# A change to a kernel

A Trainium2 kernel in raw Bass. Each change is traced through the code before it is run; then its result is given, and at the end why.

## The inputs

From the reference program:

~~~python
kernel_name = 'mk_decoder_preln_d4_seqx_r8_c445e1'
~~~

The reference program's inputs, by name, type and shape:

~~~text
x: float32 [32, 56, 128]
ctx_1024: float32 [32, 1500, 128]
mask_Bx1x1xS2_ff0: float32 [32, 1, 1, 1500]
L0_attn_key: float32 [2, 256, 128]
L0_attn_value: float32 [2, 256, 128]
L0_attn_in_proj_weight: float32 [384, 128]
L0_attn_out_proj_weight: float32 [128, 128]
L0_xattn_ln_m_w: float32 [128]
L0_xattn_ln_m_b: float32 [128]
L0_xattn_ln_l_w: float32 [128]
L0_xattn_ln_l_b: float32 [128]
L0_xattn_Wq: float32 [128, 512]
L0_xattn_Wkv: float32 [128, 1024]
L0_xattn_Wout: float32 [512, 128]
L0_ffn_Wr: float32 [8, 128]
L0_ffn_W1: float32 [8, 128, 512]
L0_ffn_b1: float32 [8, 512]
L0_ffn_Wo: float32 [512, 128]
L0_ffn_bo: float32 [128]
L0_ffn_gamma: float32 [128]
L0_ffn_beta: float32 [128]
L1_attn_time_maa_x: float32 [128]
L1_attn_time_maa_w: float32 [128]
L1_attn_time_maa_k: float32 [128]
L1_attn_time_maa_v: float32 [128]
L1_attn_time_maa_r: float32 [128]
L1_attn_time_maa_g: float32 [128]
L1_attn_time_maa_w1: float32 [128, 160]
L1_attn_time_maa_w2: float32 [5, 32, 128]
L1_attn_time_decay: float32 [128]
L1_attn_time_decay_w1: float32 [128, 64]
L1_attn_time_decay_w2: float32 [64, 128]
L1_attn_time_faaaa: float32 [2, 64]
L1_attn_Wr: float32 [128, 128]
L1_attn_Wk: float32 [128, 128]
L1_attn_Wv: float32 [128, 128]
L1_attn_Wg: float32 [128, 128]
L1_attn_Wo: float32 [128, 128]
L1_attn_ln_w: float32 [128]
L1_attn_ln_b: float32 [128]
L1_xattn_Wq: float32 [128, 128]
L1_xattn_bq: float32 [128]
L1_xattn_Wkv: float32 [128, 256]
L1_xattn_bkv: float32 [256]
L1_xattn_Wp: float32 [128, 128]
L1_xattn_bp: float32 [128]
L1_ffn_centroids: float32 [8, 128]
L1_ffn_ln_g: float32 [8, 128]
L1_ffn_ln_b: float32 [8, 128]
L1_ffn_w1: float32 [8, 128, 512]
L1_ffn_b1: float32 [8, 512]
L1_ffn_w2: float32 [8, 512, 128]
L1_ffn_b2: float32 [8, 128]
L2_attn_W_dt: float32 [128, 128]
L2_attn_b_dt: float32 [128]
L2_attn_W_B: float32 [16, 128]
L2_attn_W_C: float32 [16, 128]
L2_attn_A_log: float32 [128, 16]
L2_attn_D: float32 [128]
L2_xattn_w_cq: float32 [128]
L2_xattn_b_cq: float32 []
L2_xattn_w_c: float32 [128]
L2_xattn_b_c: float32 []
L2_xattn_w_q: float32 [128]
L2_xattn_b_q: float32 []
L2_xattn_W_l: float32 [128, 512]
L2_xattn_b_l: float32 [128]
L2_ffn_ln1_weight: float32 [128]
L2_ffn_ln1_bias: float32 [128]
L2_ffn_ln2_weight: float32 [128]
L2_ffn_ln2_bias: float32 [128]
L2_ffn_qkv_weight: float32 [192, 128]
L2_ffn_proj_weight: float32 [128, 128]
L2_ffn_router_weight: float32 [8, 128]
L2_ffn_moe_w1: float32 [8, 128, 256]
L2_ffn_moe_w2: float32 [8, 256, 128]
L3_attn_norm_scale: float32 [128]
L3_attn_wq: float32 [128, 16, 64]
L3_attn_wk: float32 [128, 16, 64]
L3_attn_wv: float32 [128, 16, 64]
L3_attn_w_out: float32 [16, 64, 128]
L3_attn_b_out: float32 [128]
L3_xattn_W: float32 [128, 256]
L3_xattn_b: float32 [128]
L3_ffn_w_gate: float32 [128, 16]
L3_ffn_w_noise: float32 [128, 16]
L3_ffn_W1: float32 [16, 128, 256]
L3_ffn_b1: float32 [16, 256]
L3_ffn_W2: float32 [16, 256, 128]
L3_ffn_b2: float32 [16, 128]
~~~

## The kernel

This version passes the check below. Parts that the changes do not touch are left out, as marked.

~~~python
from contextlib import ExitStack, contextmanager
import numpy as np
import concourse.bass as bass
from concourse import mybir
F32 = mybir.dt.float32
ALU = mybir.AluOpType
ACT = mybir.ActivationFunctionType
AX = mybir.AxisListType
BATCH, SEQ, D = 32, 56, 128
PAIRS = BATCH // 2
PT = 2 * SEQ
TOK = BATCH * SEQ
GROUP = 4
GT = GROUP * PT
CTX, TILES = 1500, 12
TP = CTX // TILES
BANKC = 4 * TP
# ... lines 18 to 24 left out
        def sb(label, shape):
            return es.enter_context(nc.sbuf_tensor(f"{name}_{label}", shape, F32))
# ... lines 27 to 31 left out
def bc(ap, shape):
    return ap.to_broadcast(shape)
# ... lines 34 to 38 left out
def normalise(nc, g, name, rounds, gain=None, shift=None):
    x, h_n, h_t, sq, ident, half = g["x"], g["h_n"], g["h_t"], g["sq"], g["ident"], g["half"]
    full = [PT, PAIRS, D]
    with stage(nc, name, "loaded summed mean centred squared sumsq var rstd normed turned copied") as (s, sb, ps):
        sums, mean, ssq, var, rstd = (sb(f"s{k}", [PT, PAIRS]) for k in range(5))
        aff = sb("affine", [D, 2])
        turn = ps("turn", [D, 4, 512])
        with nc.Block() as block:
# ... lines 47 to 53 left out
            def _(v):
                for k, (kind, eps) in enumerate(rounds):
# ... lines 56 to 64 left out
                        v.tensor_tensor(h_n[:], src[:], bc(mean[:, :, None], full), ALU.subtract).then_inc(s["centred"], 1)
# ... lines 66 to 69 left out
                    v.tensor_scalar(var[:], ssq[:], 1.0 / D, eps, ALU.mult, ALU.add).then_inc(s["var"], 1)
                    v.wait_ge(s["rstd"], n)
                    v.tensor_tensor(h_n[:], src[:], bc(rstd[:, :, None], full), ALU.mult).then_inc(s["normed"], 1)
            @block.gpsimd
            def _(pool):
                for k in range(len(rounds)):
                    pool.wait_ge(s["var"], k + 1)
                    pool.tensor_tensor(rstd[:], var[:], half[0:PT, 0:PAIRS], ALU.pow).then_inc(s["rstd"], 1)
            @block.scalar
            def _(act):
                centred = 0
                for k, (kind, eps) in enumerate(rounds):
                    if kind == "layer":
                        centred += 1
                        act.wait_ge(s["centred"], centred)
# ... lines 85 to 93 left out
                for b in range(4):
                    act.wait_ge(s["turned"], b + 1)
                    act.activation(h_t[:, b * GT:(b + 1) * GT], turn[:, b, 0:GT], ACT.Identity,
                                   scale=aff[:, 0:1] if gain is not None else 1.0,
                                   bias=aff[:, 1:2] if shift is not None else 0.0).then_inc(s["copied"], 1)
# ... lines 99 to 105 left out
HEADS = 16
# ... lines 107 to 118 left out
def softmax_vector(v, s, n, R, scores, mask, pr, mx, ls, rl):
# ... lines 120 to 124 left out
    v.tensor_reduce(mx, pr, AX.X, ALU.max).then_inc(s["rowmax"], 1)
    v.wait_ge(s["rowmax"], n)
    v.tensor_tensor(pr, pr, bc(mx[:, :, None], full), ALU.subtract).then_inc(s["shifted"], 1)
    v.wait_ge(s["probs"], n)
    v.tensor_reduce(ls, pr, AX.X, ALU.add).then_inc(s["rowsum"], 1)
    v.wait_ge(s["rowsum"], n)
    v.reciprocal(rl, ls).then_inc(s["inverse"], 1)
def turn_probs(pe, s, n, R, scores, pr, ident):
    pe.wait_ge(s["probs"], n)
    for h in range(HEADS):
        mm = pe.transpose(scores[0:R, h // 4, (h % 4) * R:(h % 4 + 1) * R], pr[:, h, :], ident[0:R, 0:R])
    mm.then_inc(s["turned"], 1)
def narrow_attention(nc, g, name, R, count, src, mask, scale, wqkv, wo_add, order=None):
    ident, h_t, x = g["ident"], g["h_t"], g["x"]
    last = "o_copied" if order else "done"
    names = ("loaded projected evacuated staged_q staged_k staged_h v_ready v_copied scores masked rowmax shifted "
             "probs rowsum inverse turned pt_act pt_vec pv o_ready o_turned o_copied out_ready done out2 added")
    with stage(nc, name, names) as (s, sb, ps):
# ... lines 143 to 145 left out
        pr = sb("pr", [R, HEADS, R]); pt = sb("pt", [R, HEADS, R]); on = sb("on", [R, D]); ot = sb("ot", [D, R])
        mx = sb("mx", [R, HEADS]); ls = sb("ls", [R, HEADS]); rl = sb("rl", [R, HEADS])
        o_t = sb("o_t", [D, TOK]) if order else None
        scores = ps("scores", [D, 4, 512]); pv = ps("pv", [D, 512]); mi = ps("mi", [D, 3, 512])
        with nc.Block() as block:
# ... lines 151 to 155 left out
            def _(pe):
# ... lines 157 to 164 left out
                with pe.Fori(0, count) as i:
# ... lines 166 to 176 left out
                    mm.then_inc(s["pv"], 1)
                    wait(pe, s, n, "o_ready")
                    pe.transpose(mi[:, 1, 0:R], on[:], ident[0:R, 0:R]).then_inc(s["o_turned"], 1)
# ... lines 180 to 182 left out
                if order:
                    pe.wait_ge(s["o_copied"], count)
                    for t in range(PAIRS):
# ... lines 186 to 189 left out
            def _(act):
                for b in range(8):
                    act.wait_ge(s["projected"], b + 1)
                    dst = (q_t if b < 4 else k_t)[:, (b % 4) * GT:(b % 4 + 1) * GT]
                    act.activation(dst, scores[:, b % 4, 0:GT], ACT.Copy, scale=scale if b < 4 else 1.0)\
# ... lines 195 to 197 left out
                with act.Fori(0, count) as i:
                    n = i + 1
                    act.wait_ge(s[last], i)
                    act.activation(src.fixed(hs), src.part(h_t, i), ACT.Copy).then_inc(s["staged_h"], 1)
                    act.activation(src.fixed(qs), src.part(q_t, i), ACT.Copy).then_inc(s["staged_q"], 1)
                    wait(act, s, n, "v_ready")
                    act.activation(vs[:], mi[0:R, 0, 0:D], ACT.Copy).then_inc(s["v_copied"], 1)
                    wait(act, s, n, "shifted")
                    act.activation(pr[:], pr[:], ACT.Exp).then_inc(s["probs"], 1)
                    wait(act, s, n, "turned")
                    act.activation(pt[:, 0:8, :].rearrange("k (a b) q -> k a (b q)", a=2), scores[0:R, 0:2, 0:4 * R], ACT.Copy)\
                        .then_inc(s["pt_act"], 1)
                    wait(act, s, n, "o_turned")
                    if order:
                        act.activation(order(o_t, i), mi[:, 1, 0:R].rearrange("d (b t) -> d b t", t=BATCH), ACT.Copy)\
                            .then_inc(s["o_copied"], 1)
                    else:
                        act.activation(ot[:], mi[:, 1, 0:R], ACT.Copy).then_inc(s["o_copied"], 1)
            @block.vector
            def _(v):
                v.wait_ge(s["evacuated"], 8)
                v.wait_ge(s["loaded"], 64)
                with v.Fori(0, count) as i:
                    n = i + 1
                    v.wait_ge(s[last], i)
                    v.tensor_tensor(src.heads(kb), src.all_heads(k_t, i), src.mask(hm), ALU.mult).then_inc(s["staged_k"], 1)
                    softmax_vector(v, s, n, R, scores, mk, pr[:], mx[:], ls[:], rl[:])
                    wait(v, s, n, "turned")
                    v.tensor_copy(pt[:, 8:16, :].rearrange("k (a b) q -> k a (b q)", a=2), scores[0:R, 2:4, 0:4 * R])\
                        .then_inc(s["pt_vec"], 1)
                    wait(v, s, n, "pv", "inverse")
                    v.tensor_tensor(on.rearrange("q (h e) -> q h e", h=HEADS), pv[0:R, 0:D].rearrange("q (h e) -> q h e", h=HEADS),
                                    bc(rl[:, :, None], [R, HEADS, 8]), ALU.mult).then_inc(s["o_ready"], 1)
# ... lines 231 to 237 left out
def l0_attention(nc, g, a):
    normalise(nc, g, "n0", [("layer", 1e-5)])
    narrow_attention(nc, g, "a0", PT, PAIRS, PairTokens, g["consts"]["causal_mask"], 8 ** -0.5,
                     a["L0_attn_in_proj_weight"], a["L0_attn_out_proj_weight"])
def rounds(eng, body):
    body(0)
    with eng.Fori(1, PAIRS - 1) as i:
        body(i)
    body(PAIRS - 1)
def l0_cross(nc, g, a):
    normalise(nc, g, "n1", [("layer", 1e-5), ("layer", 1e-5)], a["L0_xattn_ln_l_w"], a["L0_xattn_ln_l_b"])
    ident, ones, x, h_t, half = g["ident"], g["ones"], g["x"], g["h_t"], g["half"]
    QH, C, S = 8, 4, SEQ
    names = ("loaded negb heads heads_copied q_made q_act q_vec ctx0 ctx1 stats mv var rstd centred z_ready "
             "lat_ready q_ready turned freed0 freed1 scores max_ctx max_lat negmax probs sums inverse diag pl pv ol_copied mixed "
             "o_norm o_ready out_ready done")
    with stage(nc, "x0", names) as (s, sb, ps):
# ... lines 255 to 286 stand in the diff
                for dst, drm in ((wqt[:], a["L0_xattn_wq_t"]), (wkt[:], a["L0_xattn_wk_t"]), (wv[:], a["L0_xattn_wv"]), (wout[:], a["L0_xattn_wout"]),
                                 (ab[:, 0:1], a["L0_xattn_ln_m_w"]), (ab[:, 1:2], a["L0_xattn_ln_m_b"])):
                    sp.dma_start(dst, drm).then_inc(s["loaded"], 16)
                def body(i):
                    for j in range(2):
                        if not (isinstance(i, int) and i == 0):
                            sp.wait_ge(s["centred"], cnt(i, j, 1, -1))
                        sp.dma_start(cx[j][:], a["ctx"][bass.ds(i * 2 + j, 1), :, :, :].rearrange("o p t d -> (o p) t d")).then_inc(s[f"ctx{j}"], 16)
                rounds(sp, body)
            @block.tensor
            def _(pe):
                pe.wait_ge(s["loaded"], 96)
                for h in range(QH):
                    mm = pe.matmul(sc[:, h // 4, (h % 4) * D:(h % 4 + 1) * D], wqt[:, h, :], wkt[:, h, :], start=True, stop=True)
                mm.then_inc(s["heads"], 1)
                pe.wait_ge(s["heads_copied"], 1)
                for k in range(4 * QH):
                    if k >= 2:
                        pe.wait_ge(s["q_act" if k % 2 == 0 else "q_vec"], k // 2)
                    pe.matmul(sc[:, k % 2, 0:GT], mh[:, k // 4, :], h_t[:, (k % 4) * GT:(k % 4 + 1) * GT], start=True, stop=True)\
                        .then_inc(s["q_made"], 1)
# ... lines 308 to 332 stand in the diff
                    return mm
                def front(i, j, b):
                    def turn_context(bank):
                        for t in range(4):
                            mm = pe.transpose(bank[:, t * TP:(t + 1) * TP], z[j][:, 4 * b + t, :], ident[0:TP, 0:TP])
                        return mm
                    def latents(bank):
                        pe.transpose(bank[0:S, C * S:C * S + D], lt[j][:], ident[:])
                        for c in range(C):
                            mm = pe.matmul(bank[0:PT, c * S:(c + 1) * S], ql[j][:, 2 * c:2 * c + 2, :], lt[j][:], start=True, stop=True)
                        if j == 1 and not (isinstance(i, int) and i == 0):
                            mm = pair_out(i - 1, bank)
                        return mm
                    if b == 0:
                        pe.wait_ge(s["z_ready"], cnt(i, j, 1, 1))
                    if b < 3:
                        group(*front_group(i, j, b), turn_context)
                    else:
# ... lines 351 to 357 stand in the diff
                    elif not (isinstance(i, int) and i == 0 and j == 0):
                        if c == 0:
# ... lines 360 to 365 stand in the diff
                        if turned is not None and b < 2:
                            turned(b)
                    mm.then_inc(s["scores"], 1)
                def body(i):
                    for j in range(2):
                        first = isinstance(i, int) and i == 0 and j == 0
                        last = isinstance(i, int) and i == PAIRS - 1 and j == 1
                        before = (i, 0) if j else (i - 1, 1)
                        after = after_of(i, j)
# ... lines 375 to 433 stand in the diff
                act.wait_ge(s["heads"], 1)
                act.activation(mh.rearrange("k (a b) d -> k a (b d)", a=2), sc[:, 0:2, :], ACT.Copy, scale=64 ** -0.5).then_inc(s["heads_copied"], 1)
                for k in range(0, 4 * QH, 2):
                    act.wait_ge(s["q_made"], k + 1)
                    act.activation(q[:, k // 4, (k % 4) * GT:(k % 4 + 1) * GT], sc[:, 0, 0:GT], ACT.Copy).then_inc(s["q_act"], 1)
                act.wait_ge(s["q_act"], 2 * QH)
                act.wait_ge(s["q_vec"], 2 * QH)
                act.wait_ge(s["negb"], 1)
                def stage_queries(i, j):
                    cols = bass.ds((i * 2 + j) * S, S)
                    act.activation(lt[j][:], h_t[:, cols], ACT.Identity, bias=ab[:, 2:3]).then_inc(s["lat_ready"], 1)
                    act.activation(ql[j][:], q[:, :, cols], ACT.Copy)
                    act.activation(qz[j][:], q[:, :, cols], ACT.Identity, scale=ab[:, 0:1]).then_inc(s["q_ready"], 1)
                def shift_sums(i, j):
                    act.wait_ge(s["o_norm"], cnt(i, j, 1, 1))
                    act.activation(o1[:], o1[:], ACT.Identity, bias=ab[:, 1:2]).then_inc(s["o_ready"], 1)
                def exps(i, j, c):
# ... lines 451 to 468 stand in the diff
                    ins.then_inc(s["freed0"], 1)
                stage_queries(0, 0)
                front_copies(0, 0, 0)
                front_copies(0, 0, 2)
                exps(0, 0, 0)
                def body(i):
                    for j in range(2):
                        first = isinstance(i, int) and i == 0 and j == 0
# ... lines 477 to 520 stand in the diff
                v.wait_ge(s["loaded"], 96)
                v.tensor_scalar(ab[:, 2:3], ab[:, 1:2], -1.0, None, ALU.mult).then_inc(s["negb"], 1)
                for k in range(1, 4 * QH, 2):
                    v.wait_ge(s["q_made"], k + 1)
# ... lines 525 to 546 stand in the diff
                    v.tensor_tensor(x[:, i, :], turn[0:PT, bank, OUT:OUT + D], x[:, i, :], ALU.add).then_inc(s["done"], 1)
                def front_context(i, j):
                    group_ready(*front_group(i, j, 1))
                    v.tensor_copy(zt[:, BANKC:2 * BANKC], turn[:, 1, 0:BANKC]).then_inc(s["freed1"], 1)
                def front_latents(i, j):
                    group_ready(*front_group(i, j, 3))
# ... lines 553 to 561 stand in the diff
                    ins.then_inc(s["freed1"], 1)
                def maxima(i, j, c):
                    first = isinstance(i, int) and i == 0 and j == 0
                    v.wait_ge(s["scores"], cnt(i, j, C, c + 1))
                    if not (first and c < 2):
                        v.wait_ge(s["probs"], cnt(i, j, C, c - 1))
                    if not (first and c == 0):
                        v.wait_ge(s["negmax"], cnt(i, j, C, c))
# ... lines 570 to 581 stand in the diff
                def body(i):
                    for j in range(2):
                        first = isinstance(i, int) and i == 0 and j == 0
# ... lines 585 to 626 stand in the diff
ROUTE_STEPS = "r_logits r_max r_best r_order r_first r_picked "
def norm_vector(v, s, n, y, sq, st, size, eps):
    shape = list(y.shape)
    v.tensor_reduce(st[0], y, AX.X, ALU.add).then_inc(s["n_sum"], 1)
    wait(v, s, n, "n_sum")
    v.tensor_scalar(st[1], st[0], 1.0 / size, None, ALU.mult).then_inc(s["n_mean"], 1)
    wait(v, s, n, "n_mean")
    v.tensor_tensor(y, y, bc(st[1][:, :, None], shape), ALU.subtract).then_inc(s["n_centred"], 1)
# ... lines 635 to 637 left out
    v.tensor_reduce(st[2], sq, AX.X, ALU.add).then_inc(s["n_sumsq"], 1)
# ... lines 639 to 641 left out
    v.tensor_tensor(y, y, bc(st[4][:, :, None], shape), ALU.mult).then_inc(s["n_normed"], 1)
# ... lines 643 to 645 left out
def argmax_vector(v, s, n, p, value, top, rank, earlier, picked):
    shape = list(value.shape)
    v.tensor_reduce(top, value, AX.X, ALU.max).then_inc(s[p + "_max"], 1)
    wait(v, s, n, p + "_max")
    v.tensor_tensor(rank, value, bc(top[:, :, None], shape), ALU.is_equal).then_inc(s[p + "_best"], 1)
    wait(v, s, n, p + "_best")
    v.tensor_tensor(rank, rank, bc(earlier[0:shape[0], None, :], shape), ALU.mult).then_inc(s[p + "_order"], 1)
    wait(v, s, n, p + "_order")
    v.tensor_reduce(top, rank, AX.X, ALU.max).then_inc(s[p + "_first"], 1)
    wait(v, s, n, p + "_first")
    v.tensor_tensor(picked, rank, bc(top[:, :, None], shape), ALU.is_equal).then_inc(s[p + "_picked"], 1)
def l0_ffn(nc, g, a):
    normalise(nc, g, "n2", [("layer", 1e-5)])
    ident, x, h_n, h_t, C = g["ident"], g["x"], g["h_n"], g["h_t"], g["consts"]
    names = ("loaded staged picked_t mask_t spread masked inner gelu outer sum1 sum2 gained shifted done "
             + NORM_STEPS + ROUTE_STEPS)
    with stage(nc, "f0", names) as (s, sb, ps):
# ... lines 663 to 670 left out
        with nc.Block() as block:
# ... lines 672 to 679 left out
            def _(pe):
                pe.wait_ge(s["loaded"], 144)
                with pe.Fori(0, 4) as c:
# ... lines 683 to 688 left out
                    for t in range(GROUP):
                        mm = pe.transpose(spread[0:EXPERTS, 0, t * PT:(t + 1) * PT],
                                          oh[:, t, :], ident[0:PT, 0:PT])
# ... lines 692 to 709 left out
            def _(act):
                with act.Fori(0, 4) as c:
                    n = c + 1
                    act.wait_ge(s["done"], c)
                    act.activation(hs[:], h_t[:, bass.ts(c, GT)], ACT.Copy).then_inc(s["staged"], 1)
                    wait(act, s, n, "picked_t")
                    act.activation(oht[:], spread[0:EXPERTS, 0, 0:GT], ACT.Copy).then_inc(s["mask_t"], 1)
# ... lines 717 to 747 left out
def l1_attention(nc, g, a):
    normalise(nc, g, "n3", [("layer", 1e-5)])
    ident, x, h_t = g["ident"], g["x"], g["h_t"]
# ... lines 751 to 753 left out
    with stage(nc, "r1", names) as (s, sb, ps):
# ... lines 755 to 765 left out
        with nc.Block() as block:
# ... lines 767 to 775 left out
            def _(pe):
                pe.wait_ge(s["loaded"], 256)
                with pe.Fori(0, PAIRS) as i:
# ... lines 779 to 807 left out
                    pe.transpose(lo[:, 1, 0:PT], flat(y), ident[0:PT, 0:PT]).then_inc(s["y_turned"], 1)
# ... lines 809 to 834 left out
            def _(v):
# ... lines 836 to 839 left out
                with v.Fori(0, PAIRS) as i:
# ... lines 841 to 861 left out
                    for l, m in enumerate(HALVES):
                        shape = [D, 2, 64 // (2 * m), 2 * m]
# ... lines 864 to 895 left out
def l1_cross(nc, g, a):
    normalise(nc, g, "n4", [("layer", 1e-5)])
    ident, ones, x, h_t = g["ident"], g["ones"], g["x"], g["h_t"]
    C, S, KV = HEADS * SEQ // D, SEQ, 6
    TURNS = KV + 3 * C
# ... lines 901 to 903 left out
    with stage(nc, "x1", names) as (s, sb, ps):
# ... lines 905 to 907 left out
        pr = [sb(f"pr{k}", [D, CTX]) for k in range(3)]; pt = sb("pt", [TP, TILES, C * D])
        mx = sb("mx", [D, 2]); nm = sb("nm", [D, 2]); l = sb("l", [D, C]); rl = sb("rl", [D, C]); dg = sb("dg", [D, C * D])
        o1 = sb("o1", [D, 4, SEQ]); ub = sb("ub", [D, S]); ut = sb("ut", [D, PT]); acc = sb("acc", [PT, D])
        sc = ps("sc", [D, 6, 512]); turn = ps("turn", [D, 2, 512])
        oz, spread, out = sc[:, 3, :], sc[:, 4, :], sc[:, 5, :]
        def cnt(i, j, per, k):
            return i * (2 * per) + (j * per + k)
        with nc.Block() as block:
# ... lines 916 to 932 left out
            def _(pe):
# ... lines 934 to 937 left out
                def group(i, j, k, emit):
                    n = TURNS * j + k
                    if not (isinstance(i, int) and i == 0 and n < 2):
                        pe.wait_ge(s[f"freed{n % 2}"], i * TURNS + n // 2)
                    emit(turn[:, n % 2, :]).then_inc(s["turned"], 1)
                def copied(i, j, k):
                    n = TURNS * j + k
                    pe.wait_ge(s["freed0"], i * TURNS + (n + 1) // 2)
                    pe.wait_ge(s["freed1"], i * TURNS + n // 2)
# ... lines 947 to 949 left out
                def body(i):
                    for j in range(2):
                        first = isinstance(i, int) and i == 0 and j == 0
# ... lines 953 to 964 left out
                        def score(c, turned=None):
                            if c >= 2:
                                pe.wait_ge(s["masked"], cnt(i, j, C, c - 1))
                            elif c == 0 and not first:
                                pe.wait_ge(s["masked"], cnt(i, j, C, 0))
                            elif not first:
                                pe.wait_ge(s["oz_copied"], cnt(i, j, 1, 0))
                                pe.wait_ge(s["o_norm"], cnt(i, j, 1, 0))
                                if j == 0:
                                    pe.wait_ge(s["out_sum"], i)
                            for b in range(3):
                                mm = pe.matmul(sc[:, 3 * (c % 2) + b, 0:BANKC], qb[j].rearrange("d h t -> d (h t)")[:, c * D:(c + 1) * D],
                                               kt[:, b * BANKC:(b + 1) * BANKC], start=True, stop=True)
                                if turned is not None and b < 2:
                                    turn_group(turned, b)
                            mm.then_inc(s["scores"], 1)
                        def turn_group(c, b):
                            def tiles(bank):
                                for t in range(4):
                                    mm = pe.transpose(bank[0:TP, t * D:(t + 1) * D], pr[c % 3][:, (4 * b + t) * TP:(4 * b + t + 1) * TP], ident[:])
                                return mm
                            if b == 0:
                                pe.wait_ge(s["probs"], cnt(i, j, C, c + 1))
                            group(i, j, KV + 3 * c + b, tiles)
# ... lines 989 to 1013 left out
            def _(act):
# ... lines 1015 to 1018 left out
                def body(i):
                    for j in range(2):
                        first = isinstance(i, int) and i == 0 and j == 0
# ... lines 1022 to 1029 left out
                        def exps(c):
                            act.wait_ge(s["negmax"], cnt(i, j, C, c + 1))
                            if c == 0 and not first:
                                act.wait_ge(s["inverse"], cnt(i, j, 1, 0))
                            act.activation(pr[c % 3][:], pr[c % 3][:], ACT.Exp, bias=nm[:, c % 2:c % 2 + 1], accum_out=l[:, c:c + 1]).then_inc(s["probs"], 1)
# ... lines 1035 to 1058 left out
            def _(v):
# ... lines 1060 to 1066 left out
                def body(i):
                    for j in range(2):
                        first = isinstance(i, int) and i == 0 and j == 0
# ... lines 1070 to 1077 left out
                        def maxima(c):
                            v.wait_ge(s["scores"], cnt(i, j, C, c + 1))
                            if c == 0:
                                v.wait_ge(s[f"mask{j}"], i * 16 + 16)
                            if c >= 3:
                                v.wait_ge(s["turned"], cnt(i, j, TURNS, KV + 3 * (c - 2)))
                            elif not first:
                                v.wait_ge(s["turned"], cnt(i, j, TURNS, 0))
                            if not (first and c < 2):
                                v.wait_ge(s["probs"], cnt(i, j, C, c - 1))
                            apart(v)
                            v.tensor_tensor_reduce(pr[c % 3].rearrange("q (a b) -> q a b", a=3), sc[:, 3 * (c % 2):3 * (c % 2) + 3, 0:BANKC],
                                                   mk[j].rearrange("q (a b) -> q a b", a=3), 1.0, -3.0e38, ALU.add, ALU.max, mx[:, c % 2:c % 2 + 1])\
                                .then_inc(s["masked"], 1)
                            v.wait_ge(s["masked"], cnt(i, j, C, c + 1))
                            v.tensor_scalar(nm[:, c % 2:c % 2 + 1], mx[:, c % 2:c % 2 + 1], -1.0, None, ALU.mult).then_inc(s["negmax"], 1)
# ... lines 1094 to 1121 left out
def l1_ffn(nc, g, a):
    normalise(nc, g, "n5", [("layer", 1e-5)])
    ident, x, h_n, h_t, C = g["ident"], g["x"], g["h_n"], g["h_t"], g["consts"]
# ... lines 1125 to 1246 left out
def l2_attention(nc, g, a):
    normalise(nc, g, "n6", [("layer", 1e-5)])
    ident, x, h_t = g["ident"], g["x"], g["h_t"]
# ... lines 1250 to 1348 left out
def l2_cross(nc, g, a):
    normalise(nc, g, "n7", [("layer", 1e-5)])
    ident, ones, x, h_t, csum = g["ident"], g["ones"], g["x"], g["h_t"], g["ctx_sum"]
# ... lines 1352 to 1354 left out
    with stage(nc, "x2", names) as (s, sb, ps):
# ... lines 1356 to 1358 left out
        mx = sb("mx", [SEQ, 1]); nm = sb("nm", [SEQ, 1]); l = sb("l", [SEQ, 1]); il = sb("il", [SEQ, 1]); dg = sb("dg", [SEQ, SEQ])
        pvs = sb("pvs", [D, SEQ]); own = sb("own", [SEQ, 1]); row = sb("row", [1, SEQ]); r1 = sb("r1", [1, 4]); wc = sb("wc", [D, SEQ]); q2c = sb("q2c", [D, 1])
        acc = sb("acc", [PT, D])
        sc = ps("sc", [D, 3, 512]); turn = ps("turn", [D, 2, 512]); pv = ps("pv", [D, 512]); mi = ps("mi", [D, 512]); out = ps("out", [D, 512])
        with nc.Block() as block:
# ... lines 1364 to 1432 left out
            def _(v):
# ... lines 1434 to 1438 left out
                with v.Fori(0, PAIRS) as i:
                    for j in range(2):
# ... lines 1441 to 1469 left out
                        last = v.tensor_scalar(feat[:, 3, oc], feat[:, 0, oc], q2c[:, 0:1], None, ALU.mult)
# ... lines 1471 to 1476 left out
def l2_ffn(nc, g, a):
    ident, x, h_n, h_t, C = g["ident"], g["x"], g["h_n"], g["h_t"], g["consts"]
    with ExitStack() as es:
# ... lines 1480 to 1494 left out
        with stage(nc, "m2", names) as (s, sb, ps):
# ... lines 1496 to 1501 left out
            with nc.Block() as block:
# ... lines 1503 to 1547 left out
                def _(v):
                    v.wait_ge(s["loaded"], 64)
                    with v.Fori(0, 4) as c:
# ... lines 1551 to 1573 left out
                        for e in range(EXPERTS):
                            v.wait_ge(s["outer"], c * EXPERTS + (e + 1))
                            for t in range(GROUP):
                                part = outer[0:PT, e % 2, t * D:(t + 1) * D]
                                if e == 0:
                                    last = v.tensor_scalar(y[:, t, :], part, gt[:, t, e:e + 1], None, ALU.mult)
# ... lines 1580 to 1589 left out
def l3_attention(nc, g, a):
    normalise(nc, g, "n9", [("layer", 1e-5), ("rms", 1e-6)], a["L3_scale"])
    ident, x, h_t = g["ident"], g["x"], g["h_t"]
    names = ("loaded staged_h qk qk_copied v_ready v_copied scores masked rowmax shifted probs rowsum inverse turned "
             "pt_act pt_vec pv o_ready o_turned o_copied out_ready out_sum done")
    R, BLOCKS = PT, 8
# ... lines 1596 to 1598 left out
        pr = sb("pr", [R, HEADS, R]); pt = sb("pt", [R, HEADS, R]); on = sb("on", [R, 1024]); ot = sb("ot", [D, BLOCKS, R]); acc = sb("acc", [R, D])
        mx = sb("mx", [R, HEADS]); ls = sb("ls", [R, HEADS]); rl = sb("rl", [R, HEADS])
# ... lines 1601 to 1830 left out
def build(nc, a, out, consts, only=None):
    with ExitStack() as es:
        def sb(label, shape):
            return es.enter_context(nc.sbuf_tensor(label, shape, F32))
# ... lines 1835 to 1895 left out
~~~

## The check

Each version is built for the chip and then run in the instruction-level simulator with its race detector on. The run must end, and the outputs must be finite and agree with the reference within bounds. A version can fail by a data race, a semaphore race, a deadlock, NaN or inf, wrong values, a read of memory that it has not written, or a refusal by the build. The simulator fills memory that was never written with NaN and refuses most reads of bytes that still belong to an earlier tile.

## Change 1, to the kernel above

~~~diff
--- before.py
+++ after.py
@@ -255,32 +255,43 @@
         wqt = sb("wq_t", [64, QH, D]); wkt = sb("wk_t", [64, QH, D]); wv = sb("wv", [D, 512]); wout = sb("wout", [D, C, D])
         ab = sb("gain_shift", [D, 3]); mh = sb("heads", [D, QH, D]); q = sb("q", [D, QH, TOK])
         cx = [sb(f"ctx{j}", [TP, TILES, D]) for j in range(2)]; z = [sb(f"z{j}", [TP, TILES, D]) for j in range(2)]
-        bst = sb("bst", [TP, TILES, 6]); mv = sb("mv", [TP, TILES, 2]); rstd = sb("rstd", [TP, TILES, 1])
+        bst = sb("bst", [TP, TILES, 6]); mv = [sb(f"mv{j}", [TP, TILES, 2]) for j in range(2)]; rstd = sb("rstd", [TP, TILES, 1])
         zt = sb("z_t", [D, CTX]); lt = [sb(f"lat_t{j}", [D, S]) for j in range(2)]; ln = [sb(f"lat{j}", [S, D]) for j in range(2)]
         ql = [sb(f"q_lat{j}", [D, QH, S]) for j in range(2)]; qz = [sb(f"q_ctx{j}", [D, QH, S]) for j in range(2)]
-        pr = [sb(f"pr{k}", [PT, CTX + S]) for k in range(3)]; sl = sb("lat_scores", [PT, C, S]); pt = sb("pt", [TP, TILES, C * PT]); ptl = sb("ptl", [S, C * PT])
-        mx = sb("mx", [PT, 2]); nm = sb("nm", [PT, 2]); l = sb("l", [PT, C, 2]); ls = sb("ls", [PT, C]); rl = sb("rl", [PT, C])
+        pr = [sb(f"pr{k}", [PT, CTX + S]) for k in range(C)]; sl = [sb(f"lat_scores{j}", [PT, C, S]) for j in range(2)]; pt = sb("pt", [TP, TILES, C * PT]); ptl = sb("ptl", [S, C * PT])
+        mx = sb("mx", [PT, 2]); nm = sb("nm", [PT, 2]); l = [sb(f"l{j}", [PT, C, 2]) for j in range(2)]; ls = sb("ls", [PT, C]); rl = sb("rl", [PT, C])
         dg = sb("dg", [PT, C, PT]); ols = sb("ols", [D, C * PT]); o1 = sb("o1", [D, C * PT]); ut = sb("ut", [D, C, PT])
         sc = ps("sc", [D, 6, 512]); turn = ps("turn", [D, 2, 512])
         oz, ol, spread = (sc[:, b, :] for b in (3, 4, 5))
-        FRONT, CHUNKED = 4, 4 * C
-        TURNS = CHUNKED + FRONT + 2
+        FRONT = 4
+        TURNS = 4 * C + FRONT + 2
+        SHIFT = FRONT - 2
         OUT = C * S + D
         def cnt(i, j, per, k):
             return i * (2 * per) + (j * per + k)
+        def is_first(i, j):
+            return isinstance(i, int) and i == 0 and j == 0
+        def is_last(i, j):
+            return isinstance(i, int) and i == PAIRS - 1 and j == 1
+        def chunk_group(i, j, c, b):
+            if c == 0:
+                return (i, j, 2 + b if is_first(i, j) or b >= 2 else b)
+            return (i, j, 2 + 4 * c + b + (0 if c < 2 or is_last(i, j) else 2 if c == 2 else 4))
+        def front_group(i, j, b):
+            if is_first(i, j):
+                return (i, j, b - SHIFT)
+            return (*((i, 0) if j else (i - 1, 1)), (10, 11, 16, 17)[b])
+        def project_group(i, j, r):
+            return (i, j, 2 + 4 * C + r) if is_last(i, j) else (*after_of(i, j), 2 + r)
+        def after_of(i, j):
+            return (i, 1) if j == 0 else (i + 1, 0)
         def emitted(i, j, k):
-            return i * (2 * TURNS) + (FRONT + TURNS * j + k + 1)
+            return i * (2 * TURNS) + (SHIFT + TURNS * j + k + 1)
         def half_of(i, j, k):
-            n = FRONT + TURNS * j + k + 1
+            n = SHIFT + TURNS * j + k + 1
             return i * TURNS + (n + 1) // 2, i * TURNS + n // 2
-        def front_group(i, j, b):
-            if isinstance(i, int) and i == 0 and j == 0:
-                return 0, 0, b - FRONT
-            return (*((i, 0) if j else (i - 1, 1)), CHUNKED + b)
         def lat_scored(eng, i, j):
             eng.wait_ge(s["freed1"], half_of(*front_group(i, j, 3))[1])
-        def after_of(i, j):
-            return (i, 1) if j == 0 else (i + 1, 0)
         with nc.Block() as block:
             @block.sync
             def _(sp):
@@ -308,25 +319,21 @@
                 pe.wait_ge(s["q_act"], 2 * QH)
                 pe.wait_ge(s["q_vec"], 2 * QH)
                 def group(i, j, k, emit):
-                    bank = (FRONT + k) % 2
-                    if not (isinstance(i, int) and i == 0 and j == 0 and FRONT + k < 2):
+                    bank = (SHIFT + k) % 2
+                    if not (is_first(i, j) and SHIFT + k < 2):
                         pe.wait_ge(s[f"freed{bank}"], half_of(i, j, k - 2)[bank])
                     apart(pe)
                     emit(turn[:, bank, :]).then_inc(s["turned"], 1)
                 def copied(i, j, k):
-                    evens, odds = half_of(i, j, k)
-                    pe.wait_ge(s["freed0"], evens)
-                    pe.wait_ge(s["freed1"], odds)
-                def copied_one(i, j, k):
-                    bank = (FRONT + k) % 2
+                    bank = (SHIFT + k) % 2
                     pe.wait_ge(s[f"freed{bank}"], half_of(i, j, k)[bank])
-                def project(i, j, k, r):
+                def project(i, j, r):
                     def half_heads(bank):
                         for c in range(2 * r, 2 * r + 2):
                             mm = pe.matmul(bank[:, (c % 2) * PT:(c % 2 + 1) * PT], wv[:, c * D:(c + 1) * D], o1[:, c * PT:(c + 1) * PT], start=True, stop=True)
                         return mm
                     pe.wait_ge(s["o_ready"], cnt(i, j, 1, 1))
-                    group(i, j, k + r, half_heads)
+                    group(*project_group(i, j, r), half_heads)
                 def pair_out(i, bank):
                     for c in range(C):
                         mm = pe.matmul(bank[0:PT, OUT:OUT + D], ut[:, c, :], wout[:, c, :], start=(c == 0), stop=(c == C - 1))
@@ -351,7 +358,6 @@
                         pe.wait_ge(s["lat_ready"], cnt(i, j, 1, 1))
                         pe.wait_ge(s["q_ready"], cnt(i, j, 1, 1))
                         group(*front_group(i, j, 3), latents)
-                        copied(*front_group(i, j, 2))
                 def score(i, j, c, turned=None):
                     if c >= 2:
                         pe.wait_ge(s["probs"], cnt(i, j, C, c - 1))
@@ -360,6 +366,9 @@
                             pe.wait_ge(s["probs"], cnt(i, j, C, -1))
                         else:
                             pe.wait_ge(s["o_norm"], cnt(i, j, 1, 0))
+                    if c == 0:
+                        for b in (1, 2):
+                            copied(*front_group(i, j, b))
                     for b in range(3):
                         mm = pe.matmul(sc[0:PT, 3 * (c % 2) + b, 0:BANKC], qz[j][:, 2 * c:2 * c + 2, :], zt[:, b * BANKC:(b + 1) * BANKC],
                                        start=True, stop=True)
@@ -375,59 +384,62 @@
                         def turn_group(c, b):
                             def tiles(bank):
                                 if b == 3:
-                                    return pe.transpose(bank[0:S, 0:PT], pr[c % 3][:, CTX:CTX + S], ident[0:PT, 0:PT])
+                                    return pe.transpose(bank[0:S, 0:PT], pr[c][:, CTX:CTX + S], ident[0:PT, 0:PT])
                                 for t in range(4):
-                                    mm = pe.transpose(bank[0:TP, t * PT:(t + 1) * PT], pr[c % 3][:, (4 * b + t) * TP:(4 * b + t + 1) * TP], ident[0:PT, 0:PT])
+                                    mm = pe.transpose(bank[0:TP, t * PT:(t + 1) * PT], pr[c][:, (4 * b + t) * TP:(4 * b + t + 1) * TP], ident[0:PT, 0:PT])
                                 return mm
                             if b == 0:
                                 pe.wait_ge(s["probs"], cnt(i, j, C, c + 1))
-                            group(i, j, 4 * c + b, tiles)
+                            group(*chunk_group(i, j, c, b), tiles)
                         def sums(b, tiles):
                             if tiles[0] % 4 == 0:
-                                copied_one(i, j, 4 * (C - 1) + b)
+                                copied(*chunk_group(i, j, C - 1, b))
                             for t in tiles:
                                 mm = pe.matmul(oz[:, 0:C * PT], z[j][:, t, :], pt[:, t, :], start=(t == 0), stop=(t == TILES - 1))
                             return mm
-                        score(i, j, 1, None if first else lambda b: project(*before, TURNS - 2, b))
-                        turn_group(0, 0)
-                        turn_group(0, 1)
+                        def later(b):
+                            if not last:
+                                front(*after, b)
+                        if not first:
+                            turn_group(0, 0)
+                            turn_group(0, 1)
+                        score(i, j, 1, None if first else lambda b: project(*before, b))
+                        if first:
+                            turn_group(0, 0)
+                            turn_group(0, 1)
                         score(i, j, 2, lambda b: turn_group(0, 2 + b))
                         turn_group(1, 0)
                         turn_group(1, 1)
                         score(i, j, 3, lambda b: turn_group(1, 2 + b))
+                        later(0)
+                        later(1)
                         for b in range(4):
                             turn_group(2, b)
+                        later(2)
+                        later(3)
+                        if not last:
+                            score(*after, 0)
                         turn_group(3, 0)
                         turn_group(3, 1)
                         sums(0, (0, 1))
                         turn_group(3, 2)
                         sums(0, (2, 3))
                         turn_group(3, 3)
-                        sums(1, (4, 5))
-                        if not last:
-                            front(*after, 0)
-                        sums(1, (6, 7))
-                        if not last:
-                            front(*after, 1)
-                        sums(2, (8, 9))
-                        copied_one(i, j, 4 * C - 1)
+                        sums(1, (4, 5, 6, 7))
+                        copied(*chunk_group(i, j, C - 1, 3))
                         pe.matmul(ol[:, 0:C * PT], ln[j][:], ptl[:], start=True, stop=True).then_inc(s["pl"], 1)
-                        if not last:
-                            front(*after, 2)
                         pe.wait_ge(s["diag"], cnt(i, j, 1, 1))
                         pe.matmul(spread[:, 0:C * PT], ones[0:PT, :], dg[:], start=True, stop=True)
-                        mm = sums(2, (10, 11))
+                        mm = sums(2, (8, 9, 10, 11))
                         mm.then_inc(s["pv"], 1)
-                        if not last:
-                            front(*after, 3)
-                            score(*after, 0)
                 for b in range(FRONT):
                     front(0, 0, b)
                 score(0, 0, 0)
                 rounds(pe, body)
                 for r in range(2):
-                    project(PAIRS - 1, 1, CHUNKED, r)
-                copied(PAIRS - 1, 1, CHUNKED + 1)
+                    project(PAIRS - 1, 1, r)
+                for r in range(2):
+                    copied(*project_group(PAIRS - 1, 1, r))
                 pair_out(PAIRS - 1, turn[:, 0, :]).then_inc(s["out_ready"], 1)
             @block.scalar
             def _(act):
@@ -451,18 +463,16 @@
                     act.wait_ge(s["negmax"], cnt(i, j, C, c + 1))
                     if c == 0:
                         lat_scored(act, i, j)
-                        if not (isinstance(i, int) and i == 0 and j == 0):
-                            act.wait_ge(s["sums"], cnt(i, j, 1, 0))
-                    act.activation(pr[c % 3][:, CTX:CTX + S], sl[:, c, :], ACT.Exp, bias=nm[:, c % 2:c % 2 + 1], accum_out=l[:, c, 1:2])
-                    act.activation(pr[c % 3][:, 0:CTX].rearrange("q (a b) -> q a b", a=3), sc[0:PT, 3 * (c % 2):3 * (c % 2) + 3, 0:BANKC], ACT.Exp,
-                                   bias=nm[:, c % 2:c % 2 + 1], accum_out=l[:, c, 0:1]).then_inc(s["probs"], 1)
+                    act.activation(pr[c][:, CTX:CTX + S], sl[j][:, c, :], ACT.Exp, bias=nm[:, c % 2:c % 2 + 1], accum_out=l[j][:, c, 1:2])
+                    act.activation(pr[c][:, 0:CTX].rearrange("q (a b) -> q a b", a=3), sc[0:PT, 3 * (c % 2):3 * (c % 2) + 3, 0:BANKC], ACT.Exp,
+                                   bias=nm[:, c % 2:c % 2 + 1], accum_out=l[j][:, c, 0:1]).then_inc(s["probs"], 1)
                 def group_ready(i, j, k):
                     act.wait_ge(s["turned"], emitted(i, j, k))
                 def front_copies(i, j, b):
                     group_ready(*front_group(i, j, b))
                     act.activation(zt[:, b * BANKC:(b + 1) * BANKC], turn[:, 0, 0:BANKC], ACT.Copy).then_inc(s["freed0"], 1)
-                def copy_heads(i, j, k):
-                    group_ready(i, j, k)
+                def copy_heads(i, j):
+                    group_ready(*project_group(i, j, 0))
                     for e in range(2):
                         ins = act.activation(ut[64 * e:64 * e + 64, 0:2, j * S:(j + 1) * S],
                                              turn[64 * e:64 * e + 64, 0, 0:2 * PT].rearrange("d (c t) -> d c t", c=2)[:, :, e * S:(e + 1) * S], ACT.Copy)
@@ -477,44 +487,53 @@
                         last = isinstance(i, int) and i == PAIRS - 1 and j == 1
                         before = (i, 0) if j else (i - 1, 1)
                         after = after_of(i, j)
-                        def copies(c):
-                            for b in (0, 2):
-                                group_ready(i, j, 4 * c + b)
-                                act.activation(pt[:, 4 * b:4 * b + 4, c * PT:(c + 1) * PT], turn[0:TP, 0, 0:4 * PT].rearrange("p (t q) -> p t q", t=4),
-                                               ACT.Copy).then_inc(s["freed0"], 1)
+                        def copy(c, b):
+                            group_ready(*chunk_group(i, j, c, b))
+                            act.activation(pt[:, 4 * b:4 * b + 4, c * PT:(c + 1) * PT], turn[0:TP, 0, 0:4 * PT].rearrange("p (t q) -> p t q", t=4),
+                                           ACT.Copy).then_inc(s["freed0"], 1)
+                        copy(0, 0)
                         exps(i, j, 1)
                         if not first:
-                            copy_heads(*before, TURNS - 2)
-                        copies(0)
+                            copy_heads(*before)
+                        copy(0, 2)
+                        copy(1, 0)
                         exps(i, j, 2)
-                        copies(1)
-                        exps(i, j, 3)
+                        copy(1, 2)
                         if not last:
                             stage_queries(*after)
-                        copies(2)
-                        copies(3)
+                            front_copies(*after, 0)
+                        copy(2, 0)
+                        exps(i, j, 3)
+                        copy(2, 2)
                         if not last:
-                            front_copies(*after, 0)
+                            front_copies(*after, 2)
+                        copy(3, 0)
+                        if not last:
+                            exps(*after, 0)
+                        copy(3, 2)
                         act.wait_ge(s["pl"], cnt(i, j, 1, 1))
                         act.activation(ols[:], ol[:, 0:C * PT], ACT.Copy).then_inc(s["ol_copied"], 1)
-                        if not last:
-                            front_copies(*after, 2)
                         shift_sums(i, j)
-                        if not last:
-                            exps(*after, 0)
                 rounds(act, body)
-                copy_heads(PAIRS - 1, 1, CHUNKED)
+                copy_heads(PAIRS - 1, 1)
             @block.gpsimd
             def _(pool):
+                shape = [TP, TILES, D]
                 def body(i):
                     for j in range(2):
                         pool.wait_ge(s["mv"], cnt(i, j, 1, 1))
-                        if not (isinstance(i, int) and i == 0 and j == 0):
+                        if not is_first(i, j):
                             pool.wait_ge(s["z_ready"], cnt(i, j, 1, 0))
                         apart(pool)
-                        pool.tensor_scalar(rstd[:], mv[:, :, 1:2], 1e-5, None, ALU.add).then_inc(s["var"], 1)
+                        pool.tensor_scalar(rstd[:], mv[j][:, :, 1:2], 1e-5, None, ALU.add).then_inc(s["var"], 1)
                         pool.wait_ge(s["var"], cnt(i, j, 1, 1))
                         pool.tensor_tensor(rstd[:], rstd[:], half[0:TP, 0:TILES].rearrange("p (t o) -> p t o", o=1), ALU.pow).then_inc(s["rstd"], 1)
+                        if not (isinstance(i, int) and i == 0):
+                            pool.wait_ge(s["pv"], cnt(i, j, 1, -1))
+                        pool.tensor_tensor(z[j][:], cx[j][:], bc(mv[j][:, :, 0:1], shape), ALU.subtract).then_inc(s["centred"], 1)
+                        pool.wait_ge(s["centred"], cnt(i, j, 1, 1))
+                        pool.wait_ge(s["rstd"], cnt(i, j, 1, 1))
+                        pool.tensor_tensor(z[j][:], z[j][:], bc(rstd[:], shape), ALU.mult).then_inc(s["z_ready"], 1)
                 rounds(pool, body)
             @block.vector
             def _(v):
@@ -525,22 +544,15 @@
                     v.tensor_copy(q[:, k // 4, (k % 4) * GT:(k % 4 + 1) * GT], sc[:, 1, 0:GT]).then_inc(s["q_vec"], 1)
                 def statistics(i, j):
                     v.wait_ge(s[f"ctx{j}"], i * 16 + 16)
+                    if not (isinstance(i, int) and i == 0):
+                        v.wait_ge(s["z_ready"], cnt(i, j, 1, -1))
                     for t in range(TILES):
                         v.bn_stats(bst[:, t, :], cx[j][:, t, :]).then_inc(s["stats"], 1)
                     v.wait_ge(s["stats"], cnt(i, j, TILES, TILES))
                     apart(v)
                     for t in range(TILES):
-                        ins = v.bn_aggr(mv[:, t, :], bst[:, t, :])
+                        ins = v.bn_aggr(mv[j][:, t, :], bst[:, t, :])
                     ins.then_inc(s["mv"], 1)
-                def norm_context(i, j):
-                    shape = [TP, TILES, D]
-                    v.wait_ge(s["mv"], cnt(i, j, 1, 1))
-                    if not (isinstance(i, int) and i == 0):
-                        v.wait_ge(s["pv"], cnt(i, j, 1, -1))
-                    v.tensor_tensor(z[j][:], cx[j][:], bc(mv[:, :, 0:1], shape), ALU.subtract).then_inc(s["centred"], 1)
-                    v.wait_ge(s["centred"], cnt(i, j, 1, 1))
-                    v.wait_ge(s["rstd"], cnt(i, j, 1, 1))
-                    v.tensor_tensor(z[j][:], z[j][:], bc(rstd[:], shape), ALU.mult).then_inc(s["z_ready"], 1)
                 def group_ready(i, j, k):
                     v.wait_ge(s["turned"], emitted(i, j, k))
                 def add_out(i, bank):
@@ -553,9 +565,9 @@
                     if j == 1 and not (isinstance(i, int) and i == 0):
                         add_out(i - 1, 1)
                     v.tensor_copy(ln[j][:], turn[0:S, 1, C * S:C * S + D])
-                    v.tensor_copy(sl[:], turn[0:PT, 1, 0:C * S].rearrange("q (c t) -> q c t", c=C)).then_inc(s["freed1"], 1)
-                def copy_heads(i, j, k):
-                    group_ready(i, j, k)
+                    v.tensor_copy(sl[j][:], turn[0:PT, 1, 0:C * S].rearrange("q (c t) -> q c t", c=C)).then_inc(s["freed1"], 1)
+                def copy_heads(i, j):
+                    group_ready(*project_group(i, j, 1))
                     for e in range(2):
                         ins = v.tensor_copy(ut[64 * e:64 * e + 64, 2:4, j * S:(j + 1) * S],
                                             turn[64 * e:64 * e + 64, 1, 0:2 * PT].rearrange("d (c t) -> d c t", c=2)[:, :, e * S:(e + 1) * S])
@@ -570,12 +582,12 @@
                     v.tensor_reduce(mx[:, 0:1], sc[0:PT, 3 * (c % 2):3 * (c % 2) + 3, 0:BANKC], AX.XY, ALU.max).then_inc(s["max_ctx"], 1)
                     if c == 0:
                         lat_scored(v, i, j)
-                    v.tensor_reduce(mx[:, 1:2], sl[:, c, :], AX.X, ALU.max).then_inc(s["max_lat"], 1)
+                    v.tensor_reduce(mx[:, 1:2], sl[j][:, c, :], AX.X, ALU.max).then_inc(s["max_lat"], 1)
                     v.wait_ge(s["max_ctx"], cnt(i, j, C, c + 1))
                     v.wait_ge(s["max_lat"], cnt(i, j, C, c + 1))
                     v.tensor_reduce(nm[:, c % 2:c % 2 + 1], mx[:], AX.X, ALU.max, negate=True).then_inc(s["negmax"], 1)
                 statistics(0, 0)
-                norm_context(0, 0)
+                statistics(0, 1)
                 front_context(0, 0)
                 front_latents(0, 0)
                 maxima(0, 0, 0)
@@ -585,42 +597,45 @@
                         last = isinstance(i, int) and i == PAIRS - 1 and j == 1
                         before = (i, 0) if j else (i - 1, 1)
                         after = after_of(i, j)
-                        def copies(c):
-                            group_ready(i, j, 4 * c + 1)
+                        def copy_context(c):
+                            group_ready(*chunk_group(i, j, c, 1))
                             v.tensor_copy(pt[:, 4:8, c * PT:(c + 1) * PT], turn[0:TP, 1, 0:4 * PT].rearrange("p (t q) -> p t q", t=4)).then_inc(s["freed1"], 1)
-                            group_ready(i, j, 4 * c + 3)
+                        def copy_latents(c):
+                            group_ready(*chunk_group(i, j, c, 3))
                             v.tensor_copy(ptl[:, c * PT:(c + 1) * PT], turn[0:S, 1, 0:PT]).then_inc(s["freed1"], 1)
+                        copy_context(0)
                         maxima(i, j, 1)
                         if not first:
-                            copy_heads(*before, TURNS - 1)
-                        copies(0)
+                            copy_heads(*before)
+                        copy_latents(0)
                         maxima(i, j, 2)
-                        if not last:
-                            statistics(*after)
-                        copies(1)
+                        copy_context(1)
+                        copy_latents(1)
                         maxima(i, j, 3)
                         if not last:
-                            norm_context(*after)
-                        copies(2)
-                        copies(3)
+                            front_context(*after)
+                        copy_context(2)
+                        copy_latents(2)
+                        if not last:
+                            front_latents(*after)
+                            maxima(*after, 0)
+                        copy_context(3)
+                        copy_latents(3)
                         v.wait_ge(s["probs"], cnt(i, j, C, C))
-                        v.tensor_reduce(ls[:], l[:], AX.X, ALU.add).then_inc(s["sums"], 1)
+                        v.tensor_reduce(ls[:], l[j][:], AX.X, ALU.add).then_inc(s["sums"], 1)
                         v.wait_ge(s["sums"], cnt(i, j, 1, 1))
                         v.reciprocal(rl[:], ls[:]).then_inc(s["inverse"], 1)
                         v.wait_ge(s["inverse"], cnt(i, j, 1, 1))
                         v.tensor_tensor(dg[:], bc(ident[0:PT, None, 0:PT], [PT, C, PT]), bc(rl[:, :, None], [PT, C, PT]), ALU.mult).then_inc(s["diag"], 1)
-                        if not last:
-                            front_context(*after)
+                        if not last and not is_last(*after):
+                            statistics(*after_of(*after))
                         v.wait_ge(s["ol_copied"], cnt(i, j, 1, 1))
                         v.wait_ge(s["pv"], cnt(i, j, 1, 1))
                         v.scalar_tensor_tensor(o1[:], oz[:, 0:C * PT], ab[:, 0:1], ols[:], ALU.mult, ALU.add).then_inc(s["mixed"], 1)
                         v.wait_ge(s["mixed"], cnt(i, j, 1, 1))
                         v.tensor_tensor(o1[:], o1[:], spread[:, 0:C * PT], ALU.mult).then_inc(s["o_norm"], 1)
-                        if not last:
-                            front_latents(*after)
-                            maxima(*after, 0)
                 rounds(v, body)
-                copy_heads(PAIRS - 1, 1, CHUNKED + 1)
+                copy_heads(PAIRS - 1, 1)
                 v.wait_ge(s["out_ready"], 1)
                 add_out(PAIRS - 1, 0)
 NORM_STEPS = "n_sum n_mean n_centred n_squared n_sumsq n_var n_rstd n_normed "
~~~

### Trace

1. Hunks in order.
 - Tiles: `mv` and `sl` and `l` become pairs, and `pr` grows from 3 to 4. Group numbering is rebuilt with `SHIFT` = 2 and `TURNS` = 22, through `chunk_group`, `front_group`, `project_group`.
 - PE `group`/`copied`/`project` use the new numbers. `copied` waits for one bank only.
 - PE `front` loses its `copied`; `score` with c == 0 gains two.
 - PE body: `front` and `score` of the next item move before chunk 3's turns.
 - ACT: `exps` loses the `sums` wait, and the copies are interleaved.
 - Pool: takes over normalising into `z[j]` and increments `centred` and `z_ready`.
 - DVE: `statistics` gains a `z_ready` wait, `norm_context` goes, the prologue calls `statistics` twice, and statistics run two items ahead (`bst`, `mv[j]`, `cx[j]`).

2. Does PE emission match the numbers? First item: fronts -2..1, chunk 0 at 2..5, chunk 1 at 6..9, next fronts 10, 11, chunk 2 at 12..15, fronts 16, 17, chunk 3 at 18..21. A middle item: chunk 0 b=0,1 at 0, 1, projections 2, 3, chunk 0 b=2,3 at 4, 5, then the same. Last item: chunk 2 at 10..13, chunk 3 at 14..17, projections 18, 19. `TURNS` = 22 fits, and each b keeps parity k % 2.

3. Do the freed counts match? ACT frees 0, 2, 4, 6, 8, 10, 12, 14, 16, 18, 20 in that order. DVE frees 1, 3, 5, 7, 9, 11, 13, 15, 17, 19, 21. For k=0 in the first item, `half_of` gives n=3, so `freed0` is 2, which is fronts -2 and 0. This agrees.

4. Is there a cycle? PE k16 needs `freed0` of k14; ACT reaches it after `exps(3)`, whose `negmax` comes from `maxima(3)` before k11. `score(after, 0)` needs k11, k16 and `probs` at 3 of this item; none needs chunk 3's turns. DVE's `maxima(after, 0)` needs that score, and ACT's `exps(after, 0)` follows k18. PE k18 needs k16 and `probs` at 4; k21 needs k19. `diag` needs k21, and PE waits for `diag` only later. In the first item score 1 precedes k2, and both copiers begin with k2 and k3. No cycle.

5. Can a moved front overwrite `zt` still in use? `front_copies(*after, 0)` waits for k10, emitted after score 3. The Trainium skill says matmuls complete in program order, so the old reads are over. `score(after, 0)` waits for `freed1` of k11 and `freed0` of k16, which covers all three thirds.

6. PSUM `sc`: the next score 0 writes banks 0-2 after `probs` counts 3, so exp 2 has read them. Score 1 writes banks 3-5 after `o_norm`, itself after `ol_copied`. `oz` is written after k18, whose chunk waited for exp 3. No two engines share a bank.

7. Removed `sums` wait: `exps(after, 0)` writes the other `l`. Its earlier reader is the `ls` reduction of two items back, before the `o_norm` that ACT awaited in `shift_sums`. `sl[j]` is rewritten by DVE after it waited for that old item's `probs`. `ln[j]` is rewritten after DVE waited for the old `pv`, which follows `pl`. `pr[0]`'s last transposes are k4, k5, far before the new exp.

8. `pt` and `ptl`: the next chunk 0 copies wait for k0 and k1, emitted after all sums. `sums(2, (8, 9, 10, 11))` waits for k20. `ut`: `pair_out` at k17 follows k15 and k14's frees, so both halves' copies are done. These close.

9. Pool: operands are all SBUF, so the new subtract and multiply do not meet its bar on PSUM. The multiply waits for `centred` and `rstd`; the next `rstd` write waits for `z_ready`. `z[j]` waits for `pv` ≥ 2i+j-1, the last item on that buffer. The DMA into `cx[j]` waits for the same count of `centred`, and `bn_stats` precedes it through `mv`.

10. `mv[j]`: for i ≥ 1 `statistics` waits for `z_ready` ≥ 2i+j-1, so Pool's reads of that buffer are over. Ends: `not is_last(*after)` makes item 31's statistics run in body (14, 1) and none beyond.

11. `bst` stayed single. Is it protected between items? The old `norm_context` began with `v.wait_ge(s["mv"], ...)`, which proved `bn_aggr` finished before the next `bn_stats`. That wait left with the block. In the loop `statistics(*after_of(*after))` follows `maxima(*after, 0)`, whose `scores` depend on `z_ready` and thus `mv` of the next item. That closes for items 2 to 31.

12. The prologue is different. `statistics(0, 0)` ends with twelve `bn_aggr(mv[0][:, t, :], bst[:, t, :])`, and `mv` is incremented by the last. `statistics(0, 1)` waits only for `ctx1` ≥ 16, because i == 0 skips `z_ready`, then `bn_stats(bst[:, 0, :], cx[1]...)` writes. The `stats` ≥ 12 wait came before the aggregations, and `ctx1` says nothing about them. No semaphore orders the read of `bst[:, t]` before its overwrite.

13. Does DVE order alone cover it? The Trainium skill gives the queue as strict FIFO with a drain between ops, but warns the drain is no fence for same-engine read-after-write; for write-after-read it states nothing direct. The kernel itself guards exactly this shape: `maxima` waits for `negmax` at c only so that `mx` is not rewritten while the previous DVE reduction reads it. `nm` is double buffered and needs no such wait. On silicon the values would probably be right; a detector that wants a semaphore would report the pair.

14. Space: the stage adds about 7 KB per partition and comes to roughly 171,000 bytes. The global tiles are left out, so the total cannot be formed; the visible ones (`x`, `h_n`, `h_t`, probably `sq`) bring it to about 203,000 of about 212,800.

15. Weighing: numbering, banks, deadlock and the moved buffers close. The one open access is the `bst` overwrite in the doubled prologue `statistics`, where the removed `mv` wait had no successor. It is unordered on every schedule as far as semaphores go, and would be met early in the stage. Whether the detector counts same-engine overwrite-after-read is not settled; the `negmax` wait leans towards yes. The forecast is a data race, held with modest confidence against a pass.

Verdict before the run: it fails with a data race (chance of passing: 45 in 100).

### Result

The version failed with a data race.

~~~text
RaceCondition: Single-core race (core 0)
WRITE(x0_bst) without proper synchronization with prior op READ(x0_bst) which is DVE instruction #194, but this WRITE is only synchronized with DVE instructions through #193.
Prior Instruction I-2197 : DVE BNStatsAggregate out=[dt.float32@x0_mv0_set:[[24, 125], [1, 2]]] in=[dt.float32@x0_bst_set:[[72, 125], [1, 6]]] 
Current Instruction I-2210 : DVE BNStats wait:S[x0_ctx1]>=16 out=[dt.float32@x0_bst_set:[[72, 125], [1, 6]]] in=[dt.float32@x0_ctx1_set:[[1536, 125], [1, 128]]]  update:S[x0_stats]++1
~~~

## Trying a fix

Step 12 found it. Prior I-2197, DVE #194, is a `bn_aggr` reading `x0_bst` into `mv[0]`; current I-2210 is the `bn_stats` of `statistics(0, 1)`, ordered only through #193. Each `statistics` must wait for the preceding item's `mv` before writing `bst`.

~~~diff
--- before.py
+++ after.py
@@ -547,4 +547,6 @@
                     if not (isinstance(i, int) and i == 0):
                         v.wait_ge(s["z_ready"], cnt(i, j, 1, -1))
+                    if not is_first(i, j):
+                        v.wait_ge(s["mv"], cnt(i, j, 1, 0))
                     for t in range(TILES):
                         v.bn_stats(bst[:, t, :], cx[j][:, t, :]).then_inc(s["stats"], 1)
~~~

For item 1 the wait is `mv` ≥ 1, incremented by the last aggregation, so all twelve reads of `bst` are over; later items wait for 2i+j, all increments DVE has already issued, so no cycle arises. No tile grows. Counts, banks and the `z`, `mv`, `l` and `sl` pairs recount cleanly. The remaining risk is a second fault later in the stage or in the left-out parts, which the first stopped the run from reaching. Chance of passing: 85 in 100.

The patched version passed the check.

The pass confirms that a wait on `mv` before `bst` is rewritten closes the fault; the patched version was not run on a chip. "Each `statistics` must wait" is too wide: the loop's calls were already ordered, as step 11 traced, and only `statistics(0, 1)` lacked the edge. The patch cures it. A wait between the two prologue calls, or a pair of `bst` tiles, are other places, untested here.

## Why change 1 failed

The rule, from the message, is that a DVE overwrite needs a wait or an explicit drain after the earlier DVE read; queue order is not enough. The removed `norm_context` opened with `v.wait_ge(s["mv"], cnt(i, j, 1, 1))`, which had protected `bst`.

On a chip, harm looks unlikely (not run). The Trainium skill's PSUM page calls the queue strict FIFO, and its VectorE page reports stale same-engine read-after-write, removed by one intervening DVE op. Here eleven aggregates lie between the likely pair. It does not measure overwrite-after-read, so this is inference.

The trace in hindsight. The forecast before the first run was right, and step 12 decided it. One step is false. Step 6 says "No two engines share a bank", but PE writes `sc` banks that DVE's `maxima` and ACT's `exps` read; waits on `scores`, `negmax`, `probs` and `o_norm` keep them apart in time. The first result settles step 13's doubt: the detector does report a same-engine overwrite after a read. Step 14 rested partly on left-out global tiles; its stage sum recounts to 170,748 bytes, and since the build reached the simulator, space was no obstacle. Step 11's indirect chain through `scores` and `z_ready` is not contradicted, though the patched version's wait now covers those items directly too, so its pass does not test that chain alone.

To carry over. When a change calls a routine twice in a row or removes a block between two calls, check each scratch tile left single: each of the second call's compute writes must follow a wait that proves, directly or through a chain of other waits, that the first call's reads of the same bytes have finished, or, where the writing engine itself made those reads, an explicit drain of that engine. The detector asks for this even on the same VectorE queue.
